# Two graph layers: neighbour maximum with residual, then masked attention

A Trainium2 kernel in raw Bass, and a series of changes to it. Each change is traced through the code, then its result is given.

`prepare` normalises `x` into `hs` and its F16 parts `h_hi` and `h_lo`. `neighbour_max` then walks 8 tiles of 16 steps: the scalar engine makes `absent`, `edge_t` and `first`, the tensor engine transposes, ranks, picks and digests, and the vector engine keeps the maximum in `acc` and `best`. Neighbours that are not first in their block become `keys`, whose 16 largest per row select rows of `subset_max` that Pool gathers; if a row fills all 16, `flag` starts a redo over all blocks. `project` and `attend` form the second layer from `best` and `left`. Counting semaphores order the engines inside each `nc.Block()`, and on the vector engine they also order dependent instructions of the same queue.

## The inputs

The reference program's inputs, by name, type and shape:

~~~text
x: float32 [4096, 128]
adj: int32 [4096, 4096]
L1_gnn_W: float32 [128, 128]
L1_gnn_a: float32 [256, 1]
~~~

## The kernel

This version passes the check below.

~~~python
import concourse.bass as bass
from concourse import mybir
from contextlib import ExitStack
F32, F16, BF16, I32 = mybir.dt.float32, mybir.dt.float16, mybir.dt.bfloat16, mybir.dt.int32
ALU, ACT, AX = mybir.AluOpType, mybir.ActivationFunctionType, mybir.AxisListType
P = 128
N = 4096
D = 128
C = N // P
TI = 512
TILES = N // TI
ROWS = TI // P
PAIR = 2
STEPS = C // PAIR
UNIT = 4
UNITS = STEPS // UNIT
UCOLS = UNIT * PAIR * P
W = PAIR * TI
MARK = 1024.0
HSCALE = 4096.0
QUAD = 4
SUBSETS = 1 << QUAD
GROUPS = C // QUAD
WORDS = GROUPS * P
SLOTS = 16
EPS = 1e-5
FAR = 2.0 ** 93
ALPHA = 0.2
def gnn_two_layers(nc, x, adj, w, a, out):
    ctx = ExitStack()
    with ctx:
        def sb(name, shape, dt, at=None):
            return (at or ctx).enter_context(nc.sbuf_tensor(name, shape, dt))
        ident_b = sb("ident_b", [P, P], BF16)
        ident32 = sb("ident32", [P, P], F32)
        order_w = sb("order_w", [P, P], F16)
        diff_i = sb("diff_i", [P, P], I32)
        diff = sb("diff", [P, P], F32)
        best = sb("best", [P, N], F32)
        left = sb("left", [P, C, D], F32)
        x_rows = x.rearrange("(c p) d -> p c d", p=P)
        out_rows = out.rearrange("(c p) d -> p c d", p=P)
        absent_rows = nc.dram_tensor("absent_rows", (N, N), BF16).ap()
        subset_max = nc.dram_tensor("subset_max", (SUBSETS * WORDS, D), F32).ap()
        with ExitStack() as layer0:
            h_hi = sb("h_hi", [P, C, D], F16, layer0)
            h_lo = sb("h_lo", [P, C, D], F16, layer0)
            hs = sb("hs", [P, C, D], F32, layer0)
            bit_w = sb("bit_w", [P, QUAD, P], F16, layer0)
            word_i = sb("word_i", [P, ROWS, P], I32, layer0)
            word = sb("word", [P, ROWS, P], F32, layer0)
            prepare(nc, x_rows, hs, h_hi, h_lo, ident_b, ident32, order_w, diff_i, diff, bit_w, word_i, word)
            neighbour_max(nc, adj, absent_rows, subset_max, hs, h_hi, h_lo, ident_b, ident32, order_w, bit_w, word, best, left)
        with ExitStack() as layer1:
            x1 = sb("x1", [P, C, D], F32, layer1)
            wh = sb("wh", [P, C, D + 1], F32, layer1)
            score_t = sb("score_t", [P, N], F32, layer1)
            score_s = sb("score_s", [P, C], F32, layer1)
            project(nc, x_rows, w, a, ident32, best, left, x1, wh, score_t, score_s)
            attend(nc, absent_rows, out_rows, ident32, x1, wh, score_t, score_s)
def wait_apart(eng, sem, value, passed):
    eng.wait_ge(sem, value)
    eng.sem_inc(passed, 1)
def prepare(nc, x_rows, hs, h_hi, h_lo, ident_b, ident32, order_w, diff_i, diff, bit_w, word_i, word):
    ctx = ExitStack()
    with ctx:
        xs = ctx.enter_context(nc.sbuf_tensor("xs", [P, C, D], F32))
        stats = ctx.enter_context(nc.sbuf_tensor("ln1_stats", [P, C, 6], F32))
        mom = ctx.enter_context(nc.sbuf_tensor("ln1_mom", [P, C, 2], F32))
        std = ctx.enter_context(nc.sbuf_tensor("ln1_std", [P, C], F32))
        rstd = ctx.enter_context(nc.sbuf_tensor("ln1_rstd", [P, C], F32))
        eps = ctx.enter_context(nc.sbuf_tensor("ln1_eps", [P, 1], F32))
        sem = lambda name: ctx.enter_context(nc.semaphore(name))
        x_in = [sem(f"x_in{i}") for i in range(4)]
        iotas, consts, var_ready, std_ready, step = sem("iotas"), sem("consts"), sem("var_ready"), sem("std_ready"), sem("ln1_step")
        hs_ready, hi_ready = sem("hs_ready"), sem("hi_ready")
        G = C // 4
        with nc.Block() as block:
            @block.sync
            def _(sp):
                for i in range(4):
                    sp.dma_start(xs[:, i * G:(i + 1) * G, :], x_rows[:, i * G:(i + 1) * G, :]).then_inc(x_in[i], 16)
            @block.gpsimd
            def _(pool):
                pool.iota(diff_i[:, :], pattern=[[1, P]], base=0, channel_multiplier=-1).then_inc(iotas, 1)
                pool.iota(word_i[:, :, :], pattern=[[0, ROWS], [GROUPS, P]], base=0, channel_multiplier=0).then_inc(iotas, 1)
            @block.scalar
            def _(act):
                act.wait_ge(var_ready, 1)
                nc.scalar.activation(std[:, :], mom[:, :, 1], ACT.Sqrt, bias=eps[:, :]).then_inc(std_ready, 1)
                act.wait_ge(hs_ready, 1)
                nc.scalar.activation(h_hi[:, :, :], hs[:, :, :], ACT.Copy).then_inc(hi_ready, 1)
            @block.vector
            def _(dve):
                n = [0]
                def link(ins):
                    n[0] += 1
                    ins.then_inc(step, 1)
                    dve.wait_ge(step, n[0])
                nc.vector.memset(eps[:, :], EPS)
                dve.wait_ge(iotas, 2)
                nc.vector.tensor_copy(word[:, :, :], word_i[:, :, :])
                link(nc.vector.tensor_copy(diff[:, :], diff_i[:, :]))
                nc.vector.tensor_scalar(ident_b[:, :], diff[:, :], 0.0, None, ALU.is_equal)
                link(nc.vector.tensor_scalar(ident32[:, :], diff[:, :], 0.0, -MARK, ALU.is_equal, ALU.mult))
                link(nc.vector.scalar_tensor_tensor(out=order_w[:, :], in0=diff[:, :], scalar=0.0, in1=ident32[:, :],
                                                    op0=ALU.is_gt, op1=ALU.add))
                nc.vector.tensor_scalar(ident32[:, :], diff[:, :], 0.0, None, ALU.is_equal)
                for b in range(QUAD):
                    nc.vector.tensor_scalar(bit_w[:, b, :], diff[:, :], 0.0, float(WORDS << b), ALU.is_equal, ALU.mult)
                for i in range(4):
                    dve.wait_ge(x_in[i], 16)
                    for c in range(i * G, (i + 1) * G):
                        last = nc.vector.bn_stats(stats[:, c, :], xs[:, c, :])
                link(last)
                for c in range(C):
                    last = nc.vector.bn_aggr(mom[:, c, :], stats[:, c, :])
                last.then_inc(var_ready, 1)
                dve.wait_ge(std_ready, 1)
                link(nc.vector.reciprocal(rstd[:, :], std[:, :]))
                link(nc.vector.tensor_tensor(std[:, :], rstd[:, :], rstd[:, :], ALU.mult))
                link(nc.vector.scalar_tensor_tensor(out=std[:, :], in0=mom[:, :, 1], scalar=eps[:, :], in1=std[:, :],
                                                    op0=ALU.add, op1=ALU.mult))
                link(nc.vector.tensor_scalar(std[:, :], std[:, :], -0.5, 1.5, ALU.mult, ALU.add))
                link(nc.vector.tensor_tensor(rstd[:, :], rstd[:, :], std[:, :], ALU.mult))
                for c in range(C):
                    last = nc.vector.tensor_scalar(hs[:, c, :], xs[:, c, :], mom[:, c, 0:1], rstd[:, c:c + 1],
                                                   ALU.subtract, ALU.mult)
                link(last)
                link(nc.vector.tensor_scalar(hs[:, :, :], hs[:, :, :], 0.0, HSCALE, ALU.max, ALU.mult))
                nc.vector.sem_inc(hs_ready, 1)
                dve.wait_ge(hi_ready, 1)
                nc.vector.tensor_tensor(h_lo[:, :, :], hs[:, :, :], h_hi[:, :, :], ALU.subtract)
def neighbour_max(nc, adj, absent_rows, subset_max, hs, h_hi, h_lo, ident_b, ident32, order_w, bit_w, word, best, left):
    ctx = ExitStack()
    with ctx:
        sb = lambda name, shape, dt: ctx.enter_context(nc.sbuf_tensor(name, shape, dt))
        ps = lambda name, shape, dt: ctx.enter_context(nc.psum_tensor(name, shape, dt))
        sem = lambda name: ctx.enter_context(nc.semaphore(name))
        ALL = TILES * STEPS
        LOADS = TILES * UNITS
        NG = 3
        LAG = 10
        RESTS = 6
        stage = sb("stage", [P, 2, ROWS, UCOLS], I32)
        absent = sb("absent", [P, 2, ROWS, UCOLS], BF16)
        edge_t = sb("edge_t", [P, 2, W], F16)
        first = sb("first", [P, 2, W], F16)
        rest = sb("rest", [P, RESTS, W], F16)
        acc = sb("acc", [P, 2, W], F32)
        keys = sb("keys", [P, 2, ROWS, WORDS], F32)
        tops = sb("tops", [P, C, SLOTS], F32)
        entry = sb("entry", [P, C, SLOTS], I32)
        found = sb("found", [P, NG, SLOTS, D], F32)
        neg = sb("neg", [P, 1], F32)
        far = sb("far", [P, 1], F32)
        ones = sb("ones0", [P, P], F32)
        over = sb("over", [P, 2], F32)
        flag = sb("flag", [1, 1], I32)
        flip_ps = ps("flip_ps", [P, W], BF16)
        order_ps = ps("order_ps", [P, W], F32)
        pick_ps = [ps(f"pick_ps{i}", [P, W], F32) for i in range(2)]
        key_ps = ps("key_ps", [P, ROWS * P], F32)
        landed = [sem(f"landed{i}") for i in range(2)]
        kept = [sem(f"kept{i}") for i in range(2)]
        consts_made = sem("consts_made")
        mask_ready, flipped, edge_ready, ordered = sem("mask_ready"), sem("flipped"), sem("edge_ready"), sem("ordered")
        first_ready, rest_ready, picked, raised = sem("first_ready"), sem("rest_ready"), sem("picked"), sem("raised")
        digested, keyed, folded = sem("digested"), sem("keyed"), sem("folded")
        topped, entry_ready, reduced = sem("topped"), sem("entry_ready"), sem("reduced")
        gathered = [sem(f"gathered{i}") for i in range(NG)]
        joined, cleared = sem("subset_joined"), sem("subset_cleared")
        saved = [sem(f"saved{i}") for i in range(4)]
        saved_one = sem("saved_one")
        over_ready, summed, flag_ready = sem("over_ready"), sem("summed"), sem("flag_ready")
        again_in, again_flip, again_edge, again_sel, again_pick, again_max = (
            sem("again_" + e) for e in ("in", "flip", "edge", "sel", "pick", "max"))
        passed_pe, passed_dve, passed_sp = (sem("passed_" + e) for e in ("pe", "dve", "sp"))
        CHAINS = ((3, 1, 2), (7, 3, 4), (15, 7, 8), (11, 3, 8), (5, 1, 4), (13, 5, 8), (6, 2, 4), (14, 6, 8), (9, 1, 8), (10, 2, 8), (12, 4, 8))
        SINGLES = {1: 0, 2: 1, 4: 2, 8: 3}
        subset_rows = subset_max.rearrange("(m p g) d -> m p g d", p=P, g=GROUPS)
        one_of = lambda b: hs.rearrange("p (g b) d -> p b g d", b=QUAD)[:, b, :, :]
        spare = lambda i: keys[:, 1, i, :].rearrange("p (g d) -> p g d", d=D)
        slot_of = {m: i % 4 for i, (m, _, _) in enumerate(CHAINS)}
        many_of = lambda m: one_of(SINGLES[m]) if m in SINGLES else spare(slot_of[m])
        with nc.Block() as block:
            @block.sync
            def _(sp):
                def load(n):
                    q, u = n // UNITS, n % UNITS
                    sp.dma_start(stage[:, n % 2, :, :],
                                 adj[q * TI:(q + 1) * TI, u * UCOLS:(u + 1) * UCOLS].rearrange("(r p) j -> p r j", p=P)).then_inc(landed[n % 2], 16)
                def keep(n):
                    q, u = n // UNITS, n % UNITS
                    sp.dma_start(absent_rows[q * TI:(q + 1) * TI, u * UCOLS:(u + 1) * UCOLS].rearrange("(r p) j -> p r j", p=P),
                                 absent[:, n % 2, :, :]).then_inc(kept[n % 2], 16)
                load(0)
                load(1)
                for n in range(LOADS):
                    sp.wait_ge(mask_ready, (n + 1) * UNIT)
                    if n + 2 < LOADS:
                        load(n + 2)
                    keep(n)
                for i in range(2):
                    sp.wait_ge(kept[i], 16 * (LOADS // 2))
                sp.wait_ge(flag_ready, 1)
                redo = sp.value_load(flag[0:1, 0:1], min_val=0, max_val=1)
                with sp.If(redo > 0):
                    with sp.Fori(0, TILES) as q:
                        with sp.Fori(0, C) as c:
                            wait_apart(sp, again_flip, q * C + c + 1, passed_sp)
                            sp.dma_start(absent[:, 0, :, 0:P], absent_rows[bass.ds(q * TI, TI), bass.ds(c * P, P)].rearrange("(r p) j -> p r j", p=P)
                                         ).then_inc(again_in, 16)
                sp.end_ifs()
            @block.gpsimd
            def _(pool):
                for m, b in SINGLES.items():
                    nc.gpsimd.dma_start(subset_rows[m], one_of(b)).then_inc(saved_one, 16)
                for i, (m, part, bit) in enumerate(CHAINS):
                    pool.wait_ge(joined, i + 1)
                    nc.gpsimd.dma_start(subset_rows[m], spare(i % 4)).then_inc(saved[i % 4], 16)
                pool.wait_ge(saved[3], 32)
                nc.gpsimd.memset(spare(3), 0.0).then_inc(cleared, 1)
                pool.wait_ge(cleared, 1)
                nc.gpsimd.dma_start(subset_rows[0], spare(3)).then_inc(saved[3], 16)
                pool.wait_ge(saved_one, 64)
                for i in range(4):
                    pool.wait_ge(saved[i], 48)
                for n in range(C):
                    pool.wait_ge(entry_ready, n + 1)
                    if n >= NG:
                        pool.wait_ge(reduced, n - NG + 1)
                    for s in range(SLOTS):
                        nc.gpsimd.indirect_dma_start(found[:, n % NG, s, :], None, subset_max,
                                                     bass.IndirectOffsetOnAxis(entry[:, n, s:s + 1], 0)).then_inc(gathered[n % NG], 16)
            @block.scalar
            def _(act):
                def convert(g):
                    n, s = g // UNIT, g % UNIT
                    if s == 0:
                        act.wait_ge(landed[n % 2], 16 * (n // 2 + 1))
                        if n >= 2:
                            act.wait_ge(kept[n % 2], 16 * (n // 2))
                    nc.scalar.activation(absent[:, n % 2, :, s * PAIR * P:(s + 1) * PAIR * P],
                                         stage[:, n % 2, :, s * PAIR * P:(s + 1) * PAIR * P],
                                         ACT.Relu, scale=-FAR, bias=far[:, :]).then_inc(mask_ready, 1)
                def edges(g):
                    act.wait_ge(flipped, g + 1)
                    if g >= 2:
                        act.wait_ge(rest_ready, g - 1)
                    nc.scalar.activation(edge_t[:, g % 2, :], flip_ps[:, :], ACT.Relu, scale=-1.0, bias=1.0).then_inc(edge_ready, 1)
                def pick_first(g):
                    act.wait_ge(ordered, g + 1)
                    if g >= 2:
                        act.wait_ge(picked, g - 1)
                        act.wait_ge(rest_ready, g - 1)
                    nc.scalar.activation(first[:, g % 2, :], order_ps[:, :], ACT.Relu, scale=-1.0, bias=neg[:, :]).then_inc(first_ready, 1)
                act.wait_ge(consts_made, 1)
                for g in range(UNIT):
                    convert(g)
                edges(0)
                pick_first(0)
                edges(1)
                for g in range(ALL):
                    if g + 1 < ALL:
                        pick_first(g + 1)
                    if g + 2 < ALL:
                        edges(g + 2)
                    if g + UNIT < ALL:
                        convert(g + UNIT)
            @block.tensor
            def _(pe):
                def flip(g):
                    n, s = g // UNIT, g % UNIT
                    pe.wait_ge(mask_ready, g + 1)
                    if g >= 1:
                        pe.wait_ge(edge_ready, g)
                    for c in range(PAIR):
                        for r in range(ROWS):
                            last = nc.tensor.transpose(flip_ps[:, c * TI + r * P:c * TI + (r + 1) * P],
                                                       absent[:, n % 2, r, (s * PAIR + c) * P:(s * PAIR + c + 1) * P], ident_b[:, :])
                    last.then_inc(flipped, 1)
                def rank(g):
                    pe.wait_ge(edge_ready, g + 1)
                    if g >= 1:
                        pe.wait_ge(first_ready, g)
                    for c in range(PAIR):
                        last = nc.tensor.matmul(order_ps[:, c * TI:(c + 1) * TI], order_w[:, :], edge_t[:, g % 2, c * TI:(c + 1) * TI],
                                                start=True, stop=True)
                    last.then_inc(ordered, 1)
                def pick(g):
                    p = g % STEPS
                    pe.wait_ge(first_ready, g + 1)
                    if g >= 2:
                        pe.wait_ge(raised, g - 1)
                    for c in range(PAIR):
                        for part, h in enumerate((h_hi, h_lo)):
                            last = nc.tensor.matmul(pick_ps[g % 2][:, c * TI:(c + 1) * TI], h[:, p * PAIR + c, :],
                                                    first[:, g % 2, c * TI:(c + 1) * TI], start=part == 0, stop=part == 1)
                    last.then_inc(picked, 1)
                def digest(n, half):
                    if half == 0:
                        pe.wait_ge(rest_ready, 2 * n + 2)
                        if n >= 1:
                            pe.wait_ge(keyed, n)
                    for r in range(half * ROWS // 2, (half + 1) * ROWS // 2):
                        for b in range(QUAD):
                            g, c = 2 * n + b // PAIR, b % PAIR
                            last = nc.tensor.matmul(key_ps[:, r * P:(r + 1) * P], rest[:, g % RESTS, c * TI + r * P:c * TI + (r + 1) * P],
                                                    bit_w[:, b, :], start=b == 0, stop=b == QUAD - 1)
                    last.then_inc(digested, 1)
                flip(0)
                rank(0)
                flip(1)
                for g in range(ALL):
                    if g + 1 < ALL:
                        rank(g + 1)
                    if g + 2 < ALL:
                        flip(g + 2)
                    pick(g)
                    if g >= 2:
                        digest(g // 2 - 1, g % 2)
                for half in range(2):
                    digest(ALL // 2 - 1, half)
                pe.wait_ge(over_ready, 1)
                pe.wait_ge(keyed, ALL // 2)
                nc.tensor.matmul(key_ps[:, 0:1], ones[:, :], over[:, 1:2], start=True, stop=True).then_inc(summed, 1)
                pe.wait_ge(flag_ready, 1)
                redo = pe.value_load(flag[0:1, 0:1], min_val=0, max_val=1)
                pe.sem_inc(again_flip, 1)
                with pe.If(redo > 0):
                    with pe.Fori(0, TILES) as q:
                        with pe.Fori(0, C) as c:
                            wait_apart(pe, again_in, (q * C + c + 1) * 16, passed_pe)
                            for r in range(ROWS):
                                last = nc.tensor.transpose(flip_ps[:, r * P:(r + 1) * P], absent[:, 0, r, 0:P], ident_b[:, :])
                            last.then_inc(again_flip, 1)
                            with pe.Fori(0, P // 2) as e:
                                wait_apart(pe, again_sel, (q * C + c) * (P // 2) + e + 1, passed_pe)
                                for k in range(2):
                                    for part, h in enumerate((h_hi, h_lo)):
                                        last = nc.tensor.matmul(pick_ps[0][:, k * TI:(k + 1) * TI], h[:, bass.ds(c, 1), :].rearrange("p c d -> p (c d)"),
                                                                first[:, 0, k * TI:(k + 1) * TI], start=part == 0, stop=part == 1)
                                last.then_inc(again_pick, 1)
                pe.end_ifs()
            @block.vector
            def _(dve):
                V = nc.vector
                def join(i):
                    m, part, bit = CHAINS[i]
                    if i >= 4:
                        dve.wait_ge(saved[i % 4], 16 * (i // 4))
                    if i:
                        dve.wait_ge(joined, i)
                    V.tensor_tensor(spare(i % 4), many_of(part), one_of(SINGLES[bit]), ALU.max).then_inc(joined, 1)
                def remain(g):
                    dve.wait_ge(first_ready, g + 1)
                    dve.wait_ge(edge_ready, g + 1)
                    if g >= RESTS:
                        dve.wait_ge(digested, 2 * ((g - RESTS) // 2 + 1))
                    V.tensor_tensor(rest[:, g % RESTS, :], edge_t[:, g % 2, :], first[:, g % 2, :], ALU.subtract).then_inc(rest_ready, 1)
                def take(g):
                    q, p = g // STEPS, g % STEPS
                    dve.wait_ge(picked, g + 1)
                    if p == 0:
                        V.tensor_scalar(acc[:, q % 2, :], pick_ps[g % 2][:, :], 0.0, None, ALU.max).then_inc(raised, 1)
                    else:
                        dve.wait_ge(raised, g)
                        V.tensor_tensor(acc[:, q % 2, :], pick_ps[g % 2][:, :], acc[:, q % 2, :], ALU.max).then_inc(raised, 1)
                def key(n):
                    q, g = n // GROUPS, n % GROUPS
                    if n == GROUPS:
                        for i in range(4):
                            dve.wait_ge(saved[i], 48)
                    dve.wait_ge(digested, 2 * n + 2)
                    V.scalar_tensor_tensor(out=keys[:, q % 2, :, g * P:(g + 1) * P], in0=key_ps[:, :].rearrange("p (r w) -> p r w", w=P), scalar=float(g),
                                           in1=word[:, :, :], op0=ALU.add, op1=ALU.add).then_inc(keyed, 1)
                def fold(q):
                    dve.wait_ge(raised, (q + 1) * STEPS)
                    V.tensor_tensor(best[:, q * TI:(q + 1) * TI], acc[:, q % 2, 0:TI], acc[:, q % 2, TI:W], ALU.max).then_inc(folded, 1)
                def search(n, i):
                    row = keys[:, n // ROWS % 2, n % ROWS, :]
                    if i == 0:
                        dve.wait_ge(keyed, (n // ROWS + 1) * GROUPS)
                        V.max(tops[:, n, 0:8], row).then_inc(topped, 1)
                    elif i == 1:
                        dve.wait_ge(topped, 3 * n + 1)
                        V.match_replace(out=row, in_to_replace=tops[:, n, 0:8], in_values=row, imm_value=-1.0).then_inc(topped, 1)
                    elif i == 2:
                        dve.wait_ge(topped, 3 * n + 2)
                        V.max(tops[:, n, 8:16], row).then_inc(topped, 1)
                    else:
                        dve.wait_ge(topped, 3 * n + 3)
                        V.tensor_copy(entry[:, n, :], tops[:, n, :]).then_inc(entry_ready, 1)
                def gather_max(n):
                    dve.wait_ge(gathered[n % NG], 16 * SLOTS * (n // NG + 1))
                    V.tensor_reduce(left[:, n, :], found[:, n % NG, :, :].rearrange("p s d -> p d s"), AX.X, ALU.max).then_inc(reduced, 1)
                V.memset(neg[:, :], 1.0 - MARK)
                V.memset(ones[:, :], 1.0)
                V.memset(far[:, :], FAR).then_inc(consts_made, 1)
                remain(0)
                for g in range(ALL):
                    q, p = g // STEPS, g % STEPS
                    if g + 1 < ALL:
                        remain(g + 1)
                    take(g)
                    if g < len(CHAINS):
                        join(g)
                    if g % 2 == 1 and g >= 3:
                        key(g // 2 - 1)
                    if p == 0 and q >= 1:
                        fold(q - 1)
                    at = g - 2
                    if at >= STEPS:
                        n, i = at // QUAD - STEPS // QUAD, at % QUAD
                        search(n, i)
                    at = g - LAG - STEPS
                    if at >= 3 and at % QUAD == 3:
                        gather_max(at // QUAD)
                key(ALL // 2 - 1)
                fold(TILES - 1)
                done = (ALL - 1 - LAG - STEPS - 3) // QUAD + 1
                for at in range(ALL - 2, ALL + STEPS):
                    search((at - STEPS) // QUAD, at % QUAD)
                dve.wait_ge(entry_ready, C)
                V.tensor_reduce(over[:, 0:1], tops[:, :, SLOTS - 1], AX.X, ALU.max).then_inc(topped, 1)
                dve.wait_ge(topped, 3 * C + 1)
                V.tensor_scalar(over[:, 1:2], over[:, 0:1], float(WORDS), None, ALU.is_ge).then_inc(over_ready, 1)
                for n in range(done, C):
                    gather_max(n)
                dve.wait_ge(summed, 1)
                V.tensor_scalar(flag[:, :], key_ps[0:1, 0:1], 0.5, None, ALU.is_gt).then_inc(flag_ready, 1)
                dve.wait_ge(flag_ready, 1)
                redo = dve.value_load(flag[0:1, 0:1], min_val=0, max_val=1)
                with dve.If(redo > 0):
                    dve.wait_ge(folded, TILES)
                    with dve.Fori(0, TILES) as q:
                        V.memset(acc[:, 0, :], 0.0).then_inc(again_max, 1)
                        with dve.Fori(0, C) as c:
                            wait_apart(dve, again_flip, q * C + c + 2, passed_dve)
                            V.tensor_scalar(edge_t[:, 0, 0:TI], flip_ps[:, 0:TI], 0.0, None, ALU.is_equal).then_inc(again_edge, 1)
                            wait_apart(dve, again_edge, q * C + c + 1, passed_dve)
                            with dve.Fori(0, P // 2) as e:
                                for k in range(2):
                                    last = V.tensor_scalar(first[:, 0, k * TI:(k + 1) * TI], edge_t[:, 0, 0:TI], ident32[:, bass.ds(e * 2 + k, 1)], None,
                                                           ALU.mult)
                                last.then_inc(again_sel, 1)
                                wait_apart(dve, again_pick, (q * C + c) * (P // 2) + e + 1, passed_dve)
                                wait_apart(dve, again_max, q * (C * (P // 2) + 3) + c * (P // 2) + e + 1, passed_dve)
                                V.tensor_tensor(acc[:, 0, :], pick_ps[0][:, :], acc[:, 0, :], ALU.max).then_inc(again_max, 1)
                        wait_apart(dve, again_max, q * (C * (P // 2) + 3) + C * (P // 2) + 1, passed_dve)
                        V.tensor_tensor(acc[:, 0, 0:TI], acc[:, 0, 0:TI], acc[:, 0, TI:W], ALU.max).then_inc(again_max, 1)
                        wait_apart(dve, again_max, q * (C * (P // 2) + 3) + C * (P // 2) + 2, passed_dve)
                        V.tensor_tensor(best[:, bass.ds(q * TI, TI)], best[:, bass.ds(q * TI, TI)], acc[:, 0, 0:TI], ALU.max).then_inc(again_max, 1)
                        wait_apart(dve, again_max, (q + 1) * (C * (P // 2) + 3), passed_dve)
                dve.end_ifs()
def project(nc, x_rows, w, a, ident32, best, left, x1, wh, score_t, score_s):
    ctx = ExitStack()
    with ctx:
        sb = lambda name, shape, dt: ctx.enter_context(nc.sbuf_tensor(name, shape, dt))
        ps = lambda name, shape, dt: ctx.enter_context(nc.psum_tensor(name, shape, dt))
        sem = lambda name: ctx.enter_context(nc.semaphore(name))
        h = sb("h1", [P, C, D], F32)
        h_t = sb("h1_t", [P, N], F32)
        w_sb = sb("w_sb", [P, D], F32)
        w_t = sb("w_t", [P, D], F32)
        a12 = sb("a12", [P, 2], F32)
        a_wide = sb("a_wide", [P, D + 1], F32)
        wa = sb("wa", [P, D + 1], F32)
        ones = sb("ones", [P, D], F32)
        stats, mom = sb("ln2_stats", [P, C, 6], F32), sb("ln2_mom", [P, C, 2], F32)
        std, rstd, eps = sb("ln2_std", [P, C], F32), sb("ln2_rstd", [P, C], F32), sb("ln2_eps", [P, 1], F32)
        RINGB = 7
        banks = [ps(f"bank{i}", [P, 512], F32) for i in range(RINGB)]
        small_ps = ps("small_ps", [P, 512], F32)
        wt_ps, wa_ps, s_ps = small_ps[:, 0:D], small_ps[:, D:2 * D + 1], small_ps[:, 3 * D:3 * D + C]
        HALVES = 2
        GR = C // 4
        GH, CH = GR // HALVES, C // HALVES
        x_in, w_in = [sem(f"x1_in{i}") for i in range(HALVES)], sem("w_in")
        put = sem("put")
        took = sem("took")
        small_put, small_took = sem("small_put"), sem("small_took")
        joined = sem("joined_max")
        x1_made, eps_made, wide_made, mom_made, std_made, h_made, step = (sem(n) for n in (
            "x1_made", "eps_made", "wide_made", "mom_made", "std_made", "h_made", "ln2_step"))
        group = lambda t, g: t[:, g * 512:(g + 1) * 512]
        with nc.Block() as block:
            @block.sync
            def _(sp):
                sp.dma_start(w_sb[:, :], w).then_inc(w_in, 16)
                sp.dma_start(a12[:, 0:1], a[0:D, :]).then_inc(w_in, 16)
                sp.dma_start(a12[:, 1:2], a[D:2 * D, :]).then_inc(w_in, 16)
                for i in range(HALVES):
                    sp.dma_start(x1[:, i * CH:(i + 1) * CH, :], x_rows[:, i * CH:(i + 1) * CH, :]).then_inc(x_in[i], 16)
            @block.tensor
            def _(pe):
                def bank(i):
                    before = i - RINGB
                    if 0 <= before < GR:
                        pe.wait_ge(joined, before + 1)
                    elif before >= GR:
                        pe.wait_ge(took, before - GR + 1)
                    return banks[i % RINGB]
                for g in range(GR):
                    to = bank(g)
                    for c in range(4):
                        last = nc.tensor.transpose(to[:, c * P:(c + 1) * P], best[:, (g * 4 + c) * P:(g * 4 + c + 1) * P], ident32[:, :])
                    last.then_inc(put, 1)
                    if g == 3:
                        pe.wait_ge(w_in, 48)
                        nc.tensor.transpose(wt_ps, w_sb[:, :], ident32[:, :]).then_inc(small_put, 1)
                        pe.wait_ge(small_took, 1)
                        pe.wait_ge(wide_made, 1)
                        nc.tensor.matmul(wa_ps, w_t[:, :], a_wide[:, :], start=True, stop=True).then_inc(small_put, 1)
                for g in range(GR):
                    to = bank(GR + g)
                    pe.wait_ge(h_made, g + 1)
                    for c in range(4):
                        last = nc.tensor.transpose(to[:, c * P:(c + 1) * P], h[:, g * 4 + c, :], ident32[:, :])
                    last.then_inc(put, 1)
                pe.wait_ge(small_took, 2)
                for g in range(GR):
                    to = bank(2 * GR + g)
                    pe.wait_ge(took, g + 1)
                    nc.tensor.matmul(to[:, :], wa[:, 0:D], group(h_t, g), start=True, stop=True).then_inc(put, 1)
                for c in range(C):
                    last = nc.tensor.matmul(s_ps[:, c:c + 1], h_t[:, c * P:(c + 1) * P], wa[:, D:D + 1], start=True, stop=True)
                last.then_inc(small_put, 1)
                for g in range(GR):
                    to = bank(3 * GR + g)
                    for c in range(4):
                        last = nc.tensor.matmul(to[:, c * P:(c + 1) * P], h_t[:, (g * 4 + c) * P:(g * 4 + c + 1) * P], w_sb[:, :],
                                                start=True, stop=True)
                    last.then_inc(put, 1)
            @block.scalar
            def _(act):
                act.wait_ge(small_put, 1)
                nc.scalar.activation(w_t[:, :], wt_ps, ACT.Copy).then_inc(small_took, 1)
                act.wait_ge(small_put, 2)
                nc.scalar.activation(wa[:, :], wa_ps, ACT.Copy).then_inc(small_took, 1)
                act.wait_ge(eps_made, 1)
                for i in range(HALVES):
                    act.wait_ge(mom_made, i + 1)
                    nc.scalar.activation(std[:, i * CH:(i + 1) * CH], mom[:, i * CH:(i + 1) * CH, 1], ACT.Sqrt, bias=eps[:, :]).then_inc(std_made, 1)
                for i in range(3 * GR):
                    g = i % GR
                    if i == 2 * GR:
                        act.wait_ge(small_put, 3)
                        nc.scalar.activation(score_s[:, :], s_ps, ACT.Copy)
                    act.wait_ge(put, GR + i + 1)
                    src = banks[(GR + i) % RINGB][:, :]
                    if i >= 2 * GR:
                        dst, src = wh[:, g * 4:(g + 1) * 4, 0:D], src.rearrange("p (c d) -> p c d", d=D)
                    else:
                        dst = group((h_t, score_t)[i // GR], g)
                    nc.scalar.activation(dst, src, ACT.Copy).then_inc(took, 1)
            @block.vector
            def _(dve):
                n = [0]
                def link(ins):
                    n[0] += 1
                    ins.then_inc(step, 1)
                    dve.wait_ge(step, n[0])
                def moments(i):
                    dve.wait_ge(x_in[i], 16)
                    for g in range(i * GH, (i + 1) * GH):
                        dve.wait_ge(put, g + 1)
                        lg = left[:, g * 4:(g + 1) * 4, :].rearrange("p c d -> p (c d)")
                        nc.vector.tensor_tensor(lg, banks[g % RINGB][:, :], lg, ALU.max).then_inc(joined, 1)
                    for g in range(i * GH, (i + 1) * GH):
                        dve.wait_ge(joined, g + 1)
                        xg = x1[:, g * 4:(g + 1) * 4, :].rearrange("p c d -> p (c d)")
                        lg = left[:, g * 4:(g + 1) * 4, :].rearrange("p c d -> p (c d)")
                        nc.vector.scalar_tensor_tensor(out=xg, in0=lg, scalar=1.0 / HSCALE, in1=xg,
                                                       op0=ALU.mult, op1=ALU.add).then_inc(x1_made, 1)
                    dve.wait_ge(x1_made, (i + 1) * GH)
                    for c in range(i * CH, (i + 1) * CH):
                        last = nc.vector.bn_stats(stats[:, c, :], x1[:, c, :])
                    link(last)
                    for c in range(i * CH, (i + 1) * CH):
                        last = nc.vector.bn_aggr(mom[:, c, :], stats[:, c, :])
                    last.then_inc(mom_made, 1)
                def normalise(i):
                    s_, r_ = std[:, i * CH:(i + 1) * CH], rstd[:, i * CH:(i + 1) * CH]
                    dve.wait_ge(std_made, i + 1)
                    link(nc.vector.reciprocal(r_, s_))
                    link(nc.vector.tensor_tensor(s_, r_, r_, ALU.mult))
                    link(nc.vector.scalar_tensor_tensor(out=s_, in0=mom[:, i * CH:(i + 1) * CH, 1], scalar=eps[:, :], in1=s_,
                                                        op0=ALU.add, op1=ALU.mult))
                    link(nc.vector.tensor_scalar(s_, s_, -0.5, 1.5, ALU.mult, ALU.add))
                    link(nc.vector.tensor_tensor(r_, r_, s_, ALU.mult))
                    for g in range(i * GH, (i + 1) * GH):
                        for c in range(g * 4, g * 4 + 4):
                            last = nc.vector.tensor_scalar(h[:, c, :], x1[:, c, :], mom[:, c, 0:1], rstd[:, c:c + 1], ALU.subtract, ALU.mult)
                        link(last)
                        hg = h[:, g * 4:(g + 1) * 4, :]
                        nc.vector.tensor_scalar(hg, hg, 0.0, None, ALU.max).then_inc(h_made, 1)
                nc.vector.memset(eps[:, :], EPS).then_inc(eps_made, 1)
                nc.vector.memset(wh[:, :, D:D + 1], 1.0)
                link(nc.vector.memset(ones[:, :], 1.0))
                dve.wait_ge(w_in, 48)
                nc.vector.tensor_copy(a_wide[:, D:D + 1], a12[:, 0:1])
                nc.vector.tensor_scalar(a_wide[:, 0:D], ones[:, :], a12[:, 1:2], None, ALU.mult).then_inc(wide_made, 1)
                for i in range(HALVES):
                    moments(i)
                    normalise(i)
def attend(nc, absent_rows, out_rows, ident32, x1, wh, score_t, score_s):
    ctx = ExitStack()
    with ctx:
        sb = lambda name, shape, dt: ctx.enter_context(nc.sbuf_tensor(name, shape, dt))
        ps = lambda name, shape, dt: ctx.enter_context(nc.psum_tensor(name, shape, dt))
        sem = lambda name: ctx.enter_context(nc.semaphore(name))
        RING = 4
        GONE = 3
        HALF = N // 2
        GW = 1024
        GB = GW // P
        GROUPS = N // GW
        TURNS = 3
        BATCH = 4
        BATCHES = C // BATCH
        y = sb("y", [P, RING, N], F32)
        gone = sb("gone", [P, GONE, N], BF16)
        turned = sb("turned", [P, TURNS, GW], F32)
        slope_t = sb("slope_t", [P, N], F32)
        slope_s = sb("slope_s", [P, C], F32)
        top = sb("top", [P, RING], F32)
        shift = sb("shift", [P, RING], F32)
        rden = sb("rden", [P, 2], F32)
        att = sb("att", [P, 2, BATCH, D], F32)
        low = sb("low", [P, 2, BATCH, D], F32)
        turn_ps = [ps(f"turn_ps{i}", [P, GW], F32) for i in range(TURNS)]
        out_ps = [ps(f"out_ps{i}", [P, D + 1], F32) for i in range(2)]
        gone_in = [sem(f"gone_in{i}") for i in range(GONE)]
        slopes, leaned, scored, shifted, weighed = sem("slopes"), sem("leaned"), sem("scored"), sem("shifted"), sem("weighed")
        turned_g, moved, mixed = sem("turned_g"), sem("moved"), sem("mixed")
        rden_made, normed = sem("rden_made"), sem("normed")
        low_made, low_exp, kept_made, joined, finished = sem("low_made"), sem("low_exp"), sem("kept_made"), sem("joined"), sem("finished")
        stored = [sem(f"stored{i}") for i in range(2)]
        half = lambda t, r, i: t[:, r, i * HALF:(i + 1) * HALF]
        with nc.Block() as block:
            @block.sync
            def _(sp):
                for r in range(C):
                    if r >= GONE:
                        sp.wait_ge(scored, r - GONE + 1)
                    sp.dma_start(gone[:, r % GONE, :], absent_rows[r * P:(r + 1) * P, :]).then_inc(gone_in[r % GONE], 16)
            @block.vector
            def _(dve):
                def lean(r):
                    if r >= RING:
                        dve.wait_ge(turned_g, (r - RING + 1) * GROUPS)
                    nc.vector.scalar_tensor_tensor(out=y[:, r % RING, :], in0=slope_t[:, :], scalar=slope_s[:, r:r + 1],
                                                   in1=score_t[:, :], op0=ALU.max, op1=ALU.add).then_inc(leaned, 1)
                def score(r):
                    dve.wait_ge(gone_in[r % GONE], 16 * (r // GONE + 1))
                    if r >= RING:
                        dve.wait_ge(shifted, r - RING + 1)
                    dve.wait_ge(leaned, r + 1)
                    nc.vector.tensor_tensor_reduce(out=y[:, r % RING, :], in0=y[:, r % RING, :], in1=gone[:, r % GONE, :],
                                                   scale=1.0, scalar=-3e38, op0=ALU.subtract, op1=ALU.max,
                                                   accum_out=top[:, r % RING:r % RING + 1]).then_inc(scored, 1)
                def pivot(r):
                    if r >= RING:
                        dve.wait_ge(weighed, 2 * (r - RING + 1))
                    dve.wait_ge(scored, r + 1)
                    nc.vector.tensor_scalar(shift[:, r % RING:r % RING + 1], top[:, r % RING:r % RING + 1], -1.0, None, ALU.mult).then_inc(shifted, 1)
                def norm(r):
                    o, b = r // BATCH, r % BATCH
                    if b == 0 and o >= 2:
                        dve.wait_ge(finished, o - 1)
                    dve.wait_ge(mixed, (r + 1) * GROUPS)
                    nc.vector.reciprocal(rden[:, r % 2:r % 2 + 1], out_ps[r % 2][:, D:D + 1]).then_inc(rden_made, 1)
                    dve.wait_ge(rden_made, r + 1)
                    nc.vector.tensor_scalar(att[:, o % 2, b, :], out_ps[r % 2][:, 0:D], rden[:, r % 2:r % 2 + 1], None,
                                            ALU.mult).then_inc(normed, 1)
                nc.vector.tensor_scalar(slope_s[:, :], score_s[:, :], 1.0 - ALPHA, None, ALU.mult).then_inc(slopes, 1)
                for i in range(2):
                    nc.vector.tensor_scalar(slope_t[:, i * HALF:(i + 1) * HALF], score_t[:, i * HALF:(i + 1) * HALF], ALPHA - 1.0, None,
                                            ALU.mult).then_inc(slopes, 1)
                dve.wait_ge(slopes, 3)
                for r in range(3):
                    lean(r)
                for r in range(2):
                    score(r)
                    pivot(r)
                for r in range(C):
                    if r + 2 < C:
                        score(r + 2)
                        pivot(r + 2)
                    if r >= 1:
                        norm(r - 1)
                    if r + 3 < C:
                        lean(r + 3)
                norm(C - 1)
            @block.scalar
            def _(act):
                def weigh(r, i):
                    if i == 0:
                        act.wait_ge(shifted, r + 1)
                    nc.scalar.activation(half(y, r % RING, i), half(y, r % RING, i), ACT.Exp, bias=shift[:, r % RING:r % RING + 1]).then_inc(weighed, 1)
                def move(n):
                    act.wait_ge(turned_g, n + 1)
                    if n >= TURNS:
                        act.wait_ge(mixed, n - TURNS + 1)
                    nc.scalar.activation(turned[:, n % TURNS, :], turn_ps[n % TURNS][:, :], ACT.Copy).then_inc(moved, 1)
                def exp_low(o):
                    act.wait_ge(low_made, o + 1)
                    nc.scalar.activation(low[:, o % 2, :, :], low[:, o % 2, :, :], ACT.Exp).then_inc(low_exp, 1)
                for i in range(2):
                    weigh(0, i)
                for r in range(C):
                    for g in range(GROUPS):
                        if g % 2 == 0 and r + 1 < C:
                            weigh(r + 1, g // 2)
                        move(r * GROUPS + g)
                    if r >= 5 and (r - 5) % BATCH == 0:
                        exp_low((r - 5) // BATCH)
                exp_low(BATCHES - 1)
            @block.tensor
            def _(pe):
                def turn(n):
                    r, g = n // GROUPS, n % GROUPS
                    pe.wait_ge(weighed, 2 * r + g // 2 + 1)
                    if n >= TURNS:
                        pe.wait_ge(moved, n - TURNS + 1)
                    for c in range(GB):
                        last = nc.tensor.transpose(turn_ps[n % TURNS][:, c * P:(c + 1) * P], y[:, r % RING, g * GW + c * P:g * GW + (c + 1) * P],
                                                   ident32[:, :])
                    last.then_inc(turned_g, 1)
                def mix(n):
                    r, g = n // GROUPS, n % GROUPS
                    pe.wait_ge(moved, n + 1)
                    if g == 0 and r >= 2:
                        pe.wait_ge(normed, r - 1)
                    for c in range(GB):
                        last = nc.tensor.matmul(out_ps[r % 2][:, :], turned[:, n % TURNS, c * P:(c + 1) * P], wh[:, g * GB + c, :],
                                                start=g == 0 and c == 0, stop=g == GROUPS - 1 and c == GB - 1)
                    last.then_inc(mixed, 1)
                for n in range(2):
                    turn(n)
                for n in range(C * GROUPS):
                    if n + 2 < C * GROUPS:
                        turn(n + 2)
                    mix(n)
            @block.gpsimd
            def _(pool):
                def cut(o):
                    if o >= 2:
                        pool.wait_ge(stored[o % 2], 16 * (o // 2))
                    pool.wait_ge(normed, (o + 1) * BATCH)
                    nc.gpsimd.tensor_scalar(low[:, o % 2, :, :], att[:, o % 2, :, :], 0.0, None, ALU.min).then_inc(low_made, 1)
                    nc.gpsimd.tensor_scalar(att[:, o % 2, :, :], att[:, o % 2, :, :], 0.0, -1.0, ALU.max, ALU.add).then_inc(kept_made, 1)
                    pool.wait_ge(kept_made, o + 1)
                    nc.gpsimd.tensor_tensor(att[:, o % 2, :, :], att[:, o % 2, :, :], x1[:, o * BATCH:(o + 1) * BATCH, :], ALU.add).then_inc(joined, 1)
                    pool.wait_ge(joined, o + 1)
                    pool.wait_ge(low_exp, o + 1)
                    nc.gpsimd.tensor_tensor(low[:, o % 2, :, :], low[:, o % 2, :, :], att[:, o % 2, :, :], ALU.add).then_inc(finished, 1)
                    pool.wait_ge(finished, o + 1)
                    nc.gpsimd.dma_start(out_rows[:, o * BATCH:(o + 1) * BATCH, :], low[:, o % 2, :, :]).then_inc(stored[o % 2], 16)
                for o in range(BATCHES):
                    cut(o)
                for i in range(2):
                    pool.wait_ge(stored[i], 16 * (BATCHES // 2))
def kernel(x, adj, L1_gnn_W, L1_gnn_a):
    import numpy as np
    import concourse.bacc as bacc
    from concourse.bass_utils import run_bass_kernel_spmd as run
    nc = bacc.Bacc("TRN2", target_bir_lowering=False, num_devices=1)
    arrays, args = {}, []
    for name, arr in (("x", x), ("adj", adj), ("w", L1_gnn_W), ("a", L1_gnn_a)):
        arr = np.ascontiguousarray(arr)
        arrays[name] = arr
        args.append(nc.dram_tensor(name, arr.shape, mybir.dt.from_np(arr.dtype), kind="ExternalInput").ap())
    out = nc.dram_tensor("out", (N, D), F32, kind="ExternalOutput").ap()
    gnn_two_layers(nc, *args, out)
    result = run(nc, [arrays], core_ids=[0])
    return result.results[0]["out"]
~~~

## The check

Each version is built for the chip and then run in the instruction-level simulator with its race detector on. The run must end, and the outputs must be finite and agree with the reference within bounds. A version can fail by a data race (a PSUM bank conflict among them), a semaphore race, a deadlock, NaN or inf, wrong values, a read of memory that it has not written, or a refusal by the build. The simulator fills memory that was never written with NaN and refuses most reads of bytes that still belong to an earlier tile.

## Change 1, to the kernel above

This one passes the check and is taken as given; a later change starts from it.

~~~diff
--- before.py
+++ after.py
@@ -140,7 +140,7 @@
         ALL = TILES * STEPS
         LOADS = TILES * UNITS
         NG = 3
-        LAG = 10
+        LAG = 8
         RESTS = 6
         stage = sb("stage", [P, 2, ROWS, UCOLS], I32)
         absent = sb("absent", [P, 2, ROWS, UCOLS], BF16)
@@ -433,7 +433,6 @@
                 dve.wait_ge(flag_ready, 1)
                 redo = dve.value_load(flag[0:1, 0:1], min_val=0, max_val=1)
                 with dve.If(redo > 0):
-                    dve.wait_ge(folded, TILES)
                     with dve.Fori(0, TILES) as q:
                         V.memset(acc[:, 0, :], 0.0).then_inc(again_max, 1)
                         with dve.Fori(0, C) as c:
@@ -446,13 +445,12 @@
                                                            ALU.mult)
                                 last.then_inc(again_sel, 1)
                                 wait_apart(dve, again_pick, (q * C + c) * (P // 2) + e + 1, passed_dve)
-                                wait_apart(dve, again_max, q * (C * (P // 2) + 3) + c * (P // 2) + e + 1, passed_dve)
+                                wait_apart(dve, again_max, q * (C * (P // 2) + 2) + c * (P // 2) + e + 1, passed_dve)
                                 V.tensor_tensor(acc[:, 0, :], pick_ps[0][:, :], acc[:, 0, :], ALU.max).then_inc(again_max, 1)
-                        wait_apart(dve, again_max, q * (C * (P // 2) + 3) + C * (P // 2) + 1, passed_dve)
+                        wait_apart(dve, again_max, q * (C * (P // 2) + 2) + C * (P // 2) + 1, passed_dve)
                         V.tensor_tensor(acc[:, 0, 0:TI], acc[:, 0, 0:TI], acc[:, 0, TI:W], ALU.max).then_inc(again_max, 1)
-                        wait_apart(dve, again_max, q * (C * (P // 2) + 3) + C * (P // 2) + 2, passed_dve)
-                        V.tensor_tensor(best[:, bass.ds(q * TI, TI)], best[:, bass.ds(q * TI, TI)], acc[:, 0, 0:TI], ALU.max).then_inc(again_max, 1)
-                        wait_apart(dve, again_max, (q + 1) * (C * (P // 2) + 3), passed_dve)
+                        wait_apart(dve, again_max, q * (C * (P // 2) + 2) + C * (P // 2) + 2, passed_dve)
+                        V.tensor_tensor(best[:, bass.ds(q * TI, TI)], best[:, bass.ds(q * TI, TI)], acc[:, 0, 0:TI], ALU.max)
                 dve.end_ifs()
 def project(nc, x_rows, w, a, ident32, best, left, x1, wh, score_t, score_s):
     ctx = ExitStack()
~~~

## Change 2, to the kernel above

~~~diff
--- before.py
+++ after.py
@@ -406,7 +406,7 @@
                     take(g)
                     if g < len(CHAINS):
                         join(g)
-                    if g % 2 == 1 and g >= 3:
+                    if g % 2 == 0 and g >= 2:
                         key(g // 2 - 1)
                     if p == 0 and q >= 1:
                         fold(q - 1)
~~~

The change issues `key(g // 2 - 1)` at even `g` from 2 instead of odd `g` from 3, one step earlier in the vector loop. Two things are to be checked: whether the tensor engine can reach both `digest` halves that `key` awaits without vector work queued behind it, and whether `search` has finished with a half of `keys` before `key` rewrites it.

`key(n)` waits `digested` for 2n+2 and now stands at g = 2n+2, behind `remain(2n+3)` and `take(2n+2)`. The vector work ahead of it therefore yields `rest_ready` 2n+4 and `raised` 2n+3. The tensor engine issues `digest(n, 0)` in step 2n+2 and `digest(n, 1)` in step 2n+3. Up to there `pick(2n+3)` asks `raised` 2n+2, `digest(n, 0)` asks `rest_ready` 2n+2 and `keyed` n, and on the scalar engine `edges(2n+4)` asks `rest_ready` 2n+3. Nothing behind `key(n)` is needed. Even g from 2 to 126 gives n = 0 to 62, and `key(ALL // 2 - 1)` adds 63.

Tile q first rewrites its half of `keys` with `key(8q)` at g = 16q+2. For q = 1 that half holds the `spare` slots, and `key(8)` still waits all four `saved` for 48, behind the last join at g = 10. From q = 2 on the half's last searched row is 4q-5, and `search(n, i)` stands at g = 4n+18+i. Its second `V.max` reads at 16q, and the copy at 16q+1 waits `topped` 3n+3, which that read raises. The rewrite is behind that wait. The new keys are all issued by 16q+16, before `search(4q, 0)` at 16q+18.

Verdict: it passes the check.

Result: the version passed the check.

## Change 3, to the kernel above

~~~diff
--- before.py
+++ after.py
@@ -433,7 +433,6 @@
                 dve.wait_ge(flag_ready, 1)
                 redo = dve.value_load(flag[0:1, 0:1], min_val=0, max_val=1)
                 with dve.If(redo > 0):
-                    dve.wait_ge(folded, TILES)
                     with dve.Fori(0, TILES) as q:
                         V.memset(acc[:, 0, :], 0.0).then_inc(again_max, 1)
                         with dve.Fori(0, C) as c:
~~~

The change removes `dve.wait_ge(folded, TILES)` from the start of the vector engine's redo branch. Two things are to be checked: whether every `fold` write to `best` is complete before the redo reads and updates that slice, and whether the `fold` reads of `acc` are over before the redo's `memset` of `acc[:, 0, :]`.

`fold(q)` writes `best[:, q * TI:(q + 1) * TI]`. The main loop issues `fold(0)` to `fold(6)`, and `fold(TILES - 1)` follows it, still ahead of the closing searches, the reduction into `over` and the write of `flag`. Before the branch, ahead of the `value_load`, stands `dve.wait_ge(flag_ready, 1)`, whose increment hangs on that write of `flag`. The Trainium skill, page "PSUM — Partial Sum Buffer", states that the VectorE queue is strict FIFO and that an increment attached to an engine instruction fires on its completion. The `flag` write is the later instruction on that queue, so once the wait passes all eight folds are complete. `folded` already stands at 8, and the removed wait held nothing back.

The redo's `memset` writes `acc[:, 0, :]`. `fold(q)` reads half q % 2, so the folds that read half 0 are `fold(0)`, `fold(2)`, `fold(4)` and `fold(6)`, the last of them at g = 112. They all stand in front of the `flag` write, and the same `flag_ready` wait lies between them and the `memset`. Later passes are ordered by `wait_apart` on `again_max`, unchanged at 2051 increments per `q`.

Verdict: it passes the check.

Result: the version passed the check.

## Change 4, on top of change 1

~~~diff
--- before.py
+++ after.py
@@ -350,7 +350,7 @@
                     m, part, bit = CHAINS[i]
                     if i >= 4:
                         dve.wait_ge(saved[i % 4], 16 * (i // 4))
-                    if i:
+                    if part not in SINGLES:
                         dve.wait_ge(joined, i)
                     V.tensor_tensor(spare(i % 4), many_of(part), one_of(SINGLES[bit]), ALU.max).then_inc(joined, 1)
                 def remain(g):
@@ -420,8 +420,9 @@
                 key(ALL // 2 - 1)
                 fold(TILES - 1)
                 done = (ALL - 1 - LAG - STEPS - 3) // QUAD + 1
-                for at in range(ALL - 2, ALL + STEPS):
-                    search((at - STEPS) // QUAD, at % QUAD)
+                for n in range(C - ROWS, C):
+                    for i in range(4):
+                        search(n, i)
                 dve.wait_ge(entry_ready, C)
                 V.tensor_reduce(over[:, 0:1], tops[:, :, SLOTS - 1], AX.X, ALU.max).then_inc(topped, 1)
                 dve.wait_ge(topped, 3 * C + 1)
~~~

The change makes `join` wait on `joined` only when `part` is not in `SINGLES`, and rewrites the closing searches as a loop over the last `ROWS` values of `n`. Two things are to be checked: whether each `spare` slot is complete when a later `join` reads it, and whether main loop and closing loop together issue every `search(n, i)` that the `topped` and `entry_ready` counts require.

A join that reads a `spare` slot has its `part` outside `SINGLES`, so it still waits `joined` for i, and the slot it reads is complete. The slots are also rewritten. `join(3)` is `(11, 3, 8)` and reads subset 3 from `spare(0)`; `join(4)` is `(5, 1, 4)` and writes `spare(0)`. Part 1 is a single, so `join(4)` waits only `saved[0]` for 16, the store of `join(0)`. Between the two, `take(4)` waits `raised` for 4, raised by `take(3)` ahead of `join(3)`; `key(0)` and `remain(5)` wait on work that needs nothing later. No wait in front of `join(4)` covers the read by `join(3)`, so the write to `keys` races. On a chip the in-order vector queue would likely protect that read; the detector's rule is broken either way.

The main loop ends with `search(27, 1)`, and the closing loop starts at n = 28, so `search(27, 2)` and `search(27, 3)` are never issued. `search(28, 1)` waits `topped` for 85 while 81 + 2 + 1 = 84 arrive, a real deadlock. It lies behind g = 127; the race comes at g = 4.

Verdict: it fails with a data race.

Result: the version failed with a data race.

~~~text
RaceCondition: Single-core race (core 0)
WRITE(keys) without proper synchronization with prior op READ(keys) which is DVE instruction #130, but this WRITE is only synchronized with DVE instructions through #129.
Prior Instruction I-6900 : DVE TensorTensor wait:S[subset_joined]>=3 out=[dt.float32@keys_set+7168:[[8192, 128], [1, 1024]]] in=[dt.float32@keys_set+4096:[[8192, 128], [1, 1024]], dt.float32@hs_set+384:[[4096, 128], [512, 8], [1, 128]]] op=AluOpType.max  update:S[subset_joined]++1
Current Instruction I-6910 : DVE TensorTensor wait:S[saved0]>=16 out=[dt.float32@keys_set+4096:[[8192, 128], [1, 1024]]] in=[dt.float32@hs_set:[[4096, 128], [512, 8], [1, 128]], dt.float32@hs_set+256:[[4096, 128], [512, 8], [1, 128]]] op=AluOpType.max  update:S[subset_joined]++1
~~~
